# A change to a kernel

A Trainium2 kernel in raw Bass. Each change is traced through the code before it is run; then its result is given, and at the end why.

## The kernel

This version passes the check below. Parts that the changes do not touch are left out, as marked.

~~~python
from contextlib import ExitStack
import concourse.bass as bass
from concourse import mybir
F32 = mybir.dt.float32
BF16 = mybir.dt.bfloat16
I32 = mybir.dt.int32
U32 = mybir.dt.uint32
ALU = mybir.AluOpType
ACT = mybir.ActivationFunctionType
AX = mybir.AxisListType.X
P = 128
def flamingo_block(
    nc: bass.Bass,
    x: bass.AP,
    ctx_in: bass.AP,
    attn_params: bass.AP,
    row_params: bass.AP,
    shared_w: bass.AP,
    routed_w: bass.AP,
    out: bass.AP,
):
    B, S, D = x.shape
    E = routed_w.shape[0]
    H = shared_w.shape[1] // 3
    HJ = H // P
    HALF = B // 2
    SCALE = float(D) ** -0.5
    EPS = 1e-5
    BIG = 3.0e38
    TOP = 2
    TILES = TOP * B * S // P + E - 1
    ROUTE_CONSTS = 6
    ROUND = 1.5 * 2.0 ** (23 + P.bit_length() - 1)
    GROUP = 4
    GROUPS = -(-TILES // GROUP)
    SURE = TOP * B * S // P // GROUP
    PAIR = 2
    PAIRS = -(-TILES // PAIR)
    ROW = D + 1
    UP_RING = 4
    assert S == P and D == P and HALF * P == 512
    with ExitStack() as stack:
        def sb(name, shape, dt=F32):
            return stack.enter_context(nc.sbuf_tensor(name, shape, dt))
        def sem(name):
            return stack.enter_context(nc.semaphore(name))
        bank = [stack.enter_context(nc.psum_tensor(f"bank{i}", [P, 512], F32)) for i in range(8)]
# ... lines 48 to 58 left out
        ident = sb("ident", [P, P])
# ... lines 60 to 70 left out
        qk_w = sb("qk_w", [P, D])
# ... lines 72 to 82 left out
        xnT = sb("xnT", [P, B, S])
# ... lines 84 to 112 left out
        picked_score = sb("picked_score", [P, TOP, B, E])
        gate_raw = sb("gate_raw", [P, TOP * B])
        gates = sb("gates", [P, TOP * B])
        silu_t = sb("silu_t", [P, 2, 512])
        hid = sb("hid", [P, HJ, 512])
        acc = sb("acc", [P, B, D])
        tile_w = sb("tile_w", [P, TILES, 3 * P])
        tile_x = sb("tile_x", [P, TILES, ROW])
        tile_place = sb("tile_place", [P, TILES], U32)
        tile_xT = sb("tile_xT", [P, 3, PAIR * P])
        tile_silu = sb("tile_silu", [P, 2, P])
        tile_hid = sb("tile_hid", [P, 3, P])
        tile_y = sb("tile_y", [P, TILES, D])
        picked_y = sb("picked_y", [P, TOP * B, D])
        gated = sb("gated", [P, B, D])
        part = sb("part", [P, B, D])
        final = sb("final", [P, B, D])
        sorted_x = nc.dram_tensor("sorted_x", [TILES * P, ROW], F32).ap()
        placed_y = nc.dram_tensor("placed_y", [TOP * B * S + TILES * P, D], F32).ap()
        params_loaded = sem("params_loaded")
        rows_loaded = sem("rows_loaded")
        ctx_loaded = [sem(f"ctx_loaded{i}") for i in range(2)]
        x_loaded = [sem(f"x_loaded{i}") for i in range(2)]
        shared_loaded = sem("shared_loaded")
        rows_zeroed = sem("rows_zeroed")
        rows_scattered = sem("rows_scattered")
        tile_x_loaded = [sem(f"tile_x_loaded{g}") for g in range(GROUPS)]
        tile_w_loaded = [sem(f"tile_w_loaded{j}") for j in range(TILES)]
        y_placed = sem("y_placed")
        y_loaded = [sem(f"y_loaded{q}") for q in range(B // 2)]
        chosen_ready = sem("chosen_ready")
        counts_done = sem("counts_done")
        padded_ready = sem("padded_ready")
        ranks_done = sem("ranks_done")
        slot_ready = sem("slot_ready")
        tile_expert_ready = sem("tile_expert_ready")
        tile_turned = sem("tile_turned")
        tile_xT_ready = sem("tile_xT_ready")
        part_ready = sem("part_ready")
        final_ready = sem("final_ready")
        zeroed = sem("zeroed")
        consts_ready = sem("consts_ready")
        ident_ready = sem("ident_ready")
        padding_cleared = sem("padding_cleared")
        padding_ready = sem("padding_ready")
        own_place_ready = sem("own_place_ready")
        copies_ready = sem("copies_ready")
        place_ready = sem("place_ready")
        gated_ready = sem("gated_ready")
        route_consts_ready = sem("route_consts_ready")
# ... lines 163 to 167 left out
        fused_ready = sem("fused_ready")
# ... lines 169 to 178 left out
        xnT_ready = sem("xnT_ready")
# ... lines 180 to 182 left out
        g_done = sem("g_done")
# ... lines 184 to 214 left out
        r_hid_ready = sem("r_hid_ready")
        r_down_done = sem("r_down_done")
        tile_y_ready = sem("tile_y_ready")
        stored = sem("stored")
        block = stack.enter_context(nc.Block())
        x_dram = x.rearrange("b s d -> s b d")
        c_dram = ctx_in.rearrange("b s d -> s b d")
        o_dram = out.rearrange("b s d -> s b d")
        def halves(h):
            return slice(h * HALF, (h + 1) * HALF)
        def tiles(g):
            return slice(GROUP * g, min(GROUP * (g + 1), TILES))
        def tiles_in_pair(p):
            return min(PAIR, TILES - PAIR * p)
        @block.sync
        def _(sp):
            for h in range(2):
                sp.dma_start(x_sb[:, halves(h), :], x_dram[:, halves(h), :]).then_inc(x_loaded[h], 16)
            sp.dma_start(ctx_sb[:, halves(1), :], c_dram[:, halves(1), :]).then_inc(ctx_loaded[1], 16)
            sp.dma_start(shared_sb[:, :], shared_w).then_inc(shared_loaded, 16)
            sp.wait_ge(padding_ready, 1)
            sp.dma_start(sorted_x.rearrange("(j p) d -> p j d", p=P), tile_x[:, :, :]).then_inc(rows_zeroed, 16)
            def load_weights(j):
                e = sp.value_load(tile_expert[0:1, j:j + 1], min_val=0, max_val=E - 1)
                sp.dma_start(tile_w[:, j, :], routed_w[bass.ds(e, 1), :, :].rearrange("e p f -> (e p) f"))\
                  .then_inc(tile_w_loaded[j], 16)
            def load_rows(g):
                sp.dma_start(tile_x[:, tiles(g), :], sorted_x.rearrange("(j p) d -> p j d", p=P)[:, tiles(g), :])\
                  .then_inc(tile_x_loaded[g], 16)
            def more_groups(g):
                if g < GROUPS:
                    with sp.If(count > GROUP * g):
                        if g + 1 < GROUPS:
                            load_rows(g + 1)
                        for j in range(tiles(g).start, tiles(g).stop):
                            load_weights(j)
                        more_groups(g + 1)
                    with sp.Else():
                        sp.wait_ge(y_placed, 16 * GROUP * g)
                else:
                    sp.wait_ge(y_placed, 16 * TILES)
            sp.wait_ge(tile_expert_ready, 2)
            for j in range(GROUP * SURE):
                load_weights(j)
            count = sp.value_load(tile_count[0:1, 0:1], min_val=GROUP * SURE, max_val=TILES)
            sp.wait_ge(rows_scattered, 16 * TOP * B)
            for g in range(SURE + 1):
                load_rows(g)
            more_groups(SURE)
            for q in range(B // 2):
                sp.dma_start(picked_y[:, 4 * q:4 * q + 4, :],
                             placed_y[0:TOP * B * S, :].rearrange("(n s) d -> s n d", s=S)[:, 4 * q:4 * q + 4, :])\
                  .then_inc(y_loaded[q], 16)
            for q in range(B // 2):
                sp.wait_ge(final_ready, q + 1)
                sp.dma_start(o_dram[:, 2 * q:2 * q + 2, :], final[:, 2 * q:2 * q + 2, :]).then_inc(stored, 16)
            sp.wait_ge(stored, 16 * (B // 2))
        @block.gpsimd
        def _(pool):
            pool.memset(ident[:, :], 0.0).then_inc(zeroed, 1)
            pool.wait_ge(zeroed, 1)
            pool.affine_select(out=ident[:, :], in_=ident[:, :], compare_op=ALU.not_equal, fill=1.0,
                               base=0, pattern=[[-1, P]], channel_multiplier=1).then_inc(ident_ready, 1)
            pool.memset(neg_half[:, :], -0.5).then_inc(consts_ready, 1)
            pool.memset(ones_mat[:, :], 1.0).then_inc(consts_ready, 1)
            pool.memset(ones_row[:, :], 1.0).then_inc(consts_ready, 1)
            pool.iota(x2n[:, :, :, D], pattern=[[S, TOP], [TOP * S, B]], base=0, channel_multiplier=1,
                      allow_small_or_imprecise_dtypes=True).then_inc(own_place_ready, 1)
            def inverse_deviation(n, h):
                pool.wait_ge(var_ready, 2 * n + h + 1)
                pool.tensor_tensor(rstd[:, n, halves(h)], var_eps[:, n, halves(h)], neg_half[:, :], ALU.pow)\
                    .then_inc(rstd_ready, 1)
            pool.wait_ge(consts_ready, 3)
# ... lines 288 to 291 left out
            pool.iota(expert_index[:, :], pattern=[[1, E]], base=0, channel_multiplier=0,
                      allow_small_or_imprecise_dtypes=True).then_inc(route_consts_ready, 1)
            pool.iota(tile_start[:, :], pattern=[[P, TILES]], base=0, channel_multiplier=0,
                      allow_small_or_imprecise_dtypes=True).then_inc(route_consts_ready, 1)
            pool.memset(earlier_token[:, :], 1.0).then_inc(zeroed, 1)
            pool.memset(expert_order[:, :, :], 1.0).then_inc(zeroed, 1)
# ... lines 298 to 303 left out
            for h in range(2):
                pool.wait_ge(x_loaded[h], 16)
                pool.tensor_tensor(xb[:, halves(h), :], x_sb[:, halves(h), :],
                                   out_bias[:, None, :].to_broadcast([P, HALF, D]), ALU.add).then_inc(xb_ready, 1)
            pool.memset(tile_x[:, :, :], 0.0).then_inc(padding_cleared, 1)
            pool.wait_ge(padding_cleared, 1)
            pool.iota(tile_x[:, :, D], pattern=[[P, TILES]], base=TOP * B * S, channel_multiplier=1,
                      allow_small_or_imprecise_dtypes=True).then_inc(padding_ready, 1)
            inverse_deviation(1, 0)
            inverse_deviation(1, 1)
            pool.wait_ge(rows_zeroed, 16)
            pool.wait_ge(slot_ready, 1)
            pool.wait_ge(own_place_ready, 1)
            for k in range(TOP):
                for b in range(B):
                    if k == 0:
                        pool.wait_ge(x2n_ready, b + 1)
                    else:
                        pool.wait_ge(copies_ready, 1)
                    pool.indirect_dma_start(sorted_x[:, :], bass.IndirectOffsetOnAxis(slot[:, k * B + b:k * B + b + 1], 0),
                                            x2n[:, k, b, :], None).then_inc(rows_scattered, 16)
            pool.wait_ge(tile_expert_ready, 2)
            count = pool.value_load(tile_count[0:1, 0:1], min_val=GROUP * SURE, max_val=TILES)
            def group(g):
                pool.wait_ge(place_ready, g + 1)
                for j in range(tiles(g).start, tiles(g).stop):
                    pool.wait_ge(tile_y_ready, j + 1)
                    pool.indirect_dma_start(placed_y[:, :], bass.IndirectOffsetOnAxis(tile_place[:, j:j + 1], 0),
                                            tile_y[:, j, :], None).then_inc(y_placed, 16)
            def more_groups(g):
                if g < GROUPS:
                    with pool.If(count > GROUP * g):
                        group(g)
                        more_groups(g + 1)
            for g in range(SURE):
                group(g)
            more_groups(SURE)
        @block.scalar
        def _(act):
            act.dma_start(params[:, :], attn_params).then_inc(params_loaded, 16)
            act.dma_start(ctx_sb[:, halves(0), :], c_dram[:, halves(0), :]).then_inc(ctx_loaded[0], 16)
            act.dma_start(rows[:, :], row_params.to_broadcast([P, D + E + 2])).then_inc(rows_loaded, 16)
            nc.scalar.preload_act_table(ACT.Exp)
            act.wait_ge(wo_turned, 1)
            nc.scalar.copy(woT[:, :], bank[0][:, 0:128]).then_inc(woT_ready, 1)
            act.wait_ge(fused_done, 1)
            nc.scalar.copy(qk_w[:, :], bank[1][:, 0:128]).then_inc(fused_ready, 1)
            nc.scalar.copy(u_col[:, :], bank[1][:, 128:129]).then_inc(fused_ready, 1)
            act.wait_ge(rows_loaded, 16)
            nc.scalar.activation(tanh_g[:, :], gains, ACT.Tanh).then_inc(tanh_ready, 1)
            for h in range(2):
                act.wait_ge(ctx_turned, h + 1)
                nc.scalar.copy(ctxT[:, halves(h), :], bank[2 + h][:, :].rearrange("p (b s) -> p b s", b=HALF)).then_inc(ctxT_ready, 1)
            for h in range(2):
                act.wait_ge(xn_turned, h + 1)
                nc.scalar.copy(xnT[:, halves(h), :], bank[4 + h][:, :].rearrange("p (b s) -> p b s", b=HALF)).then_inc(xnT_ready, 1)
            act.wait_ge(fused_done, 2)
            nc.scalar.copy(vo_w[:, :], bank[6][:, 0:128]).then_inc(vo_w_ready, 1)
            act.wait_ge(tanh_ready, 1)
            nc.scalar.mul(out_bias[:, :], bank[6][:, 128:256], tanh_g[:, 0:1]).then_inc(bias_ready, 1)
            for h in range(2):
                act.wait_ge(neg_ready, h + 1)
                for b in range(HALF):
                    k = HALF * h + b
# ... lines 368 to 371 left out
            for h in range(2):
                act.wait_ge(x2_turned, h + 1)
                nc.scalar.copy(x2T[:, halves(h), :], bank[h][:, :].rearrange("p (b s) -> p b s", b=HALF)).then_inc(x2T_ready, 1)
            act.wait_ge(logits_ready, 1)
            nc.scalar.activation(scores[:, :, :], logits[:, :, :], ACT.Sigmoid).then_inc(sigmoid_ready, 1)
            act.wait_ge(shift_ready, 1)
            def normalise(b):
                nc.scalar.activation(x2n[:, 0, b, 0:D], x2[:, b, :], ACT.Identity, bias=shift[:, b:b + 1],
                                     scale=rstd[:, 1, b:b + 1]).then_inc(x2n_ready, 1)
            def copy_turned(h):
                act.wait_ge(x2n_turned, h + 1)
                nc.scalar.copy(x2nT[:, halves(h), :], bank[h][:, :].rearrange("p (b s) -> p b s", b=HALF)).then_inc(x2nT_ready, 1)
            for b in range(B):
                normalise(b)
                if b == B - 3:
                    copy_turned(0)
            nc.scalar.preload_act_table(ACT.Silu)
            for k in range(2 * HJ):
                act.wait_ge(up_done, k + 1)
                if k >= 2:
                    act.wait_ge(hid_ready, k - 1)
                nc.scalar.activation(silu_t[:, k % 2, :], bank[4 + 2 * (k % 2)][:, :], ACT.Silu).then_inc(silu_ready, 1)
                if k == 0:
                    copy_turned(1)
                    act.wait_ge(x2n_ready, B)
                    nc.scalar.copy(x2n[:, 1, :, 0:D], x2n[:, 0, :, 0:D]).then_inc(copies_ready, 1)
            act.wait_ge(tile_expert_ready, 2)
            count = act.value_load(tile_count[0:1, 0:1], min_val=GROUP * SURE, max_val=TILES)
            def turned(p):
                act.wait_ge(tile_turned, p + 1)
                n = P * tiles_in_pair(p)
                nc.scalar.copy(tile_xT[:, p % 3, 0:n], bank[2 + p % 2][:, 0:n]).then_inc(tile_xT_ready, 1)
            def group(g):
                for j in range(tiles(g).start, tiles(g).stop):
                    act.wait_ge(r_up_done, j + 1)
                    if j >= 2:
                        act.wait_ge(r_hid_ready, j - 1)
                    nc.scalar.activation(tile_silu[:, j % 2, :], bank[4 + j % UP_RING][:, 0:P], ACT.Silu).then_inc(r_silu_ready, 1)
                    if j % PAIR == 0 and j // PAIR + 1 < PAIRS:
                        turned(j // PAIR + 1)
            def more_groups(g):
                if g < GROUPS:
                    with act.If(count > GROUP * g):
                        group(g)
                        more_groups(g + 1)
            turned(0)
            for g in range(SURE):
                group(g)
            more_groups(SURE)
            act.wait_ge(gates_ready, 1)
            for b in range(B):
                act.wait_ge(y_loaded[b // 2], 16)
                nc.scalar.mul(gated[:, b, :], picked_y[:, TOP * b, :], gates[:, b:b + 1]).then_inc(gated_ready, 1)
        @block.vector
        def _(dve):
            def moments(n, src, h):
                for b in range(HALF):
                    k = HALF * h + b
                    nc.vector.bn_stats(stats[:, n, k, :], src[:, k, :]).then_inc(stats_ready, 1)
                for b in range(HALF):
                    k = HALF * h + b
                    dve.wait_ge(stats_ready, B * n + k + 1)
                    nc.vector.bn_aggr(mean_var[:, n, k, :], stats[:, n, k, :]).then_inc(moments_ready, 1)
                dve.wait_ge(moments_ready, B * n + HALF * (h + 1))
                nc.vector.tensor_scalar(var_eps[:, n, halves(h)], mean_var[:, n, halves(h), 1], EPS, None, ALU.add)\
                    .then_inc(var_ready, 1)
            def normalise(n, src, dst, h, ready):
                dve.wait_ge(rstd_ready, 2 * n + h + 1)
                for b in range(HALF):
                    k = HALF * h + b
                    nc.vector.tensor_scalar(dst[:, k, :], src[:, k, :], mean_var[:, n, k, 0:1], rstd[:, n, k:k + 1],
                                            ALU.subtract, ALU.mult).then_inc(ready, 1)
# ... lines 444 to 450 left out
            dve.wait_ge(consts_ready, 3)
            nc.vector.tensor_scalar(bv_mat[:, :], ones_mat[:, :], bv_col, None, ALU.mult).then_inc(bv_ready, 1)
            dve.wait_ge(router_sum_done, 1)
            nc.vector.scalar_tensor_tensor(router_c[:, :], bank[7][:, 0:E], -1.0 / D, rw_sb, ALU.mult, ALU.add)\
                .then_inc(router_ready, 1)
            for h in range(2):
                dve.wait_ge(g_done, h + 1)
                dve.wait_ge(fused_ready, 2)
                nc.vector.tensor_scalar(gT[:, halves(h), :], bank[h][:, :].rearrange("p (b s) -> p b s", b=HALF),
                                        u_col[:, 0:1], None, ALU.add).then_inc(g_ready, 1)
            for h in range(2):
                dve.wait_ge(scores_done, h + 1)
                nc.vector.reduce_max(row_max[:, halves(h)], bank[2 + h][:, :].rearrange("p (b s) -> p b s", b=HALF), AX)\
                    .then_inc(max_ready, 1)
                dve.wait_ge(max_ready, h + 1)
                nc.vector.tensor_scalar(neg_max[:, halves(h)], row_max[:, halves(h)], -SCALE, None, ALU.mult).then_inc(neg_ready, 1)
            for h in range(2):
                dve.wait_ge(vo_done, h + 1)
                nc.vector.tensor_copy(vo[:, halves(h), :], bank[6 + h][:, :].rearrange("p (b s) -> p b s", b=HALF)).then_inc(vo_ready, 1)
                dve.wait_ge(probs_ready, HALF * (h + 1))
                nc.vector.reciprocal(inv_sum[:, halves(h)], row_sum[:, halves(h)]).then_inc(inv_ready, 1)
                dve.wait_ge(tanh_ready, 1)
                dve.wait_ge(inv_ready, h + 1)
                nc.vector.tensor_scalar(coef[:, halves(h)], inv_sum[:, halves(h)], tanh_g[:, 0:1], None, ALU.mult).then_inc(coef_ready, 1)
                dve.wait_ge(probs_turned, h + 1)
                nc.vector.tensor_copy(probsT[:, halves(h), :], bank[4 + h][:, :].rearrange("p (b s) -> p b s", b=HALF)).then_inc(probsT_ready, 1)
            for h in range(2):
                dve.wait_ge(pv_done, h + 1)
# ... lines 479 to 489 left out
            nc.vector.tensor_tensor(logits[:, :, :], bank[2][:, 0:B * E].rearrange("p (b e) -> p b e", b=B),
                                    rstd[:, 1, :, None].to_broadcast([P, B, E]), ALU.mult).then_inc(logits_ready, 1)
            nc.vector.scalar_tensor_tensor(shift[:, :], mean_var[:, 1, :, 0], -1.0, rstd[:, 1, :], ALU.mult, ALU.mult)\
                .then_inc(shift_ready, 1)
            steps = [0]
            def step(ins):
                ins.then_inc(route_step, 1)
                steps[0] += 1
                dve.wait_ge(route_step, steps[0])
# ... lines 499 to 513 left out
            def share(k):
                dve.wait_ge(silu_ready, k + 1)
                if k >= HJ:
                    dve.wait_ge(down_done, k - HJ + 1)
                nc.vector.tensor_tensor(hid[:, k % HJ, :], silu_t[:, k % 2, :], bank[5 + 2 * (k % 2)][:, :], ALU.mult)\
                    .then_inc(hid_ready, 1)
            def add_residual(t):
                dve.wait_ge(down_done, HJ * (t + 1))
                nc.vector.scalar_tensor_tensor(acc[:, halves(t), :], bank[t][:, :].rearrange("p (b s) -> p b s", b=HALF), tanh_g[:, 1:2],
                                               x2[:, halves(t), :], ALU.mult, ALU.add).then_inc(acc_ready, 1)
            def slots():
                dve.wait_ge(counts_done, 1)
# ... lines 526 to 534 left out
                step(nc.vector.tensor_tensor(passed[:, :, :], bank[2][0:1, None, 256 + E:256 + 2 * E].to_broadcast([1, TILES, E]),
                                             tile_start[:, :, None].to_broadcast([1, TILES, E]), ALU.is_le))
                step(nc.vector.reduce_sum(tile_expert_f[:, :], passed[:, :, :], AX))
                nc.vector.tensor_scalar(tile_expert[:, :], tile_expert_f[:, :], float(E - 1), None, ALU.min).then_inc(tile_expert_ready, 1)
                nc.vector.tensor_scalar(tile_count[:, :], bank[2][0:1, 256 + 2 * E - 1:256 + 2 * E], 1.0 / P, None, ALU.mult)\
                    .then_inc(tile_expert_ready, 1)
            def make_gates():
                step(nc.vector.tensor_tensor(picked_score[:, :, :, :].rearrange("p k b e -> p k (b e)"),
                                             onehot[:, :, :, :].rearrange("p k b e -> p k (b e)"),
                                             scores[:, :, :].rearrange("p b e -> p (b e)")[:, None, :].to_broadcast([P, TOP, B * E]), ALU.mult))
                step(nc.vector.reduce_sum(gate_raw[:, :], picked_score[:, :, :, :].rearrange("p k b e -> p (k b) e"), AX))
                nc.vector.tensor_scalar(gates[:, :], gate_raw[:, :], tanh_g[:, 1:2], None, ALU.mult).then_inc(gates_ready, 1)
            slots()
            for k in range(1, 2 * HJ):
                share(k)
                if k == 1:
                    make_gates()
                if k == HJ + 1:
                    add_residual(0)
            add_residual(1)
            dve.wait_ge(tile_expert_ready, 2)
            count = dve.value_load(tile_count[0:1, 0:1], min_val=GROUP * SURE, max_val=TILES)
            def evacuate(j):
                dve.wait_ge(r_down_done, j + 1)
                nc.vector.tensor_copy(tile_y[:, j, :], bank[j % 2][:, 0:D]).then_inc(tile_y_ready, 1)
            def group(g):
                dve.wait_ge(tile_x_loaded[g], 16)
                nc.vector.tensor_copy(tile_place[:, tiles(g)], tile_x[:, tiles(g), D]).then_inc(place_ready, 1)
                for j in range(tiles(g).start, tiles(g).stop):
                    dve.wait_ge(r_silu_ready, j + 1)
                    if j >= 3:
                        dve.wait_ge(r_down_done, j - 2)
                    nc.vector.tensor_tensor(tile_hid[:, j % 3, :], tile_silu[:, j % 2, :], bank[4 + j % UP_RING][:, P:2 * P], ALU.mult)\
                        .then_inc(r_hid_ready, 1)
                    if j == 1:
                        evacuate(0)
                    elif j > 2:
                        evacuate(j - 2)
            def more_groups(g):
                if g < GROUPS:
                    with dve.If(count > GROUP * g):
                        group(g)
                        more_groups(g + 1)
                    with dve.Else():
                        evacuate(GROUP * g - 2)
                        evacuate(GROUP * g - 1)
                else:
                    evacuate(TILES - 2)
                    evacuate(TILES - 1)
            for g in range(SURE):
                group(g)
            more_groups(SURE)
            dve.wait_ge(gates_ready, 1)
            dve.wait_ge(acc_ready, 2)
            for q in range(B // 2):
                dve.wait_ge(y_loaded[q], 16)
                for b in (2 * q, 2 * q + 1):
                    nc.vector.scalar_tensor_tensor(part[:, b, :], picked_y[:, TOP * b + 1, :], gates[:, B + b:B + b + 1], acc[:, b, :],
                                                   ALU.mult, ALU.add).then_inc(part_ready, 1)
                dve.wait_ge(part_ready, 2 * q + 2)
                dve.wait_ge(gated_ready, 2 * q + 2)
                nc.vector.tensor_tensor(final[:, 2 * q:2 * q + 2, :], gated[:, 2 * q:2 * q + 2, :], part[:, 2 * q:2 * q + 2, :], ALU.add)\
                    .then_inc(final_ready, 1)
        @block.tensor
        def _(pe):
            def keep_warm(n):
                for _ in range(n):
                    nc.tensor.transpose(bank[7][:, 0:P], ident[:, :], ident[:, :])
            pe.wait_ge(ident_ready, 1)
            keep_warm(7)
            pe.wait_ge(params_loaded, 16)
            nc.tensor.transpose(bank[0][:, 0:128], wo_sb, ident[:, :]).then_inc(wo_turned, 1)
            nc.tensor.matmul(bank[1][:, 0:128], wq_sb, wk_sb, start=True, stop=True)
            nc.tensor.matmul(bank[1][:, 128:129], wk_sb, bq_col, start=True, stop=True).then_inc(fused_done, 1)
            def turn(dst, src, h, done):
                for b in range(HALF):
                    last = nc.tensor.transpose(dst[:, b * P:(b + 1) * P], src[:, HALF * h + b, :], ident[:, :])
                last.then_inc(done, 1)
            for h in range(2):
                pe.wait_ge(ctx_loaded[h], 16)
                turn(bank[2 + h], ctx_sb, h, ctx_turned)
            for h in range(2):
                pe.wait_ge(xn_ready, HALF * (h + 1))
                turn(bank[4 + h], xn, h, xn_turned)
            nc.tensor.matmul(bank[7][:, 0:E], ones_mat[:, :], rw_sb, start=True, stop=True).then_inc(router_sum_done, 1)
            pe.wait_ge(woT_ready, 1)
            nc.tensor.matmul(bank[6][:, 0:128], wv_sb, woT[:, :], start=True, stop=True)
            pe.wait_ge(bv_ready, 1)
            pe.wait_ge(rows_loaded, 16)
            nc.tensor.matmul(bank[6][:, 128:256], bv_mat[:, :], woT[:, :], start=True, stop=False)
            nc.tensor.matmul(bank[6][:, 128:256], ones_row[:, :], bo_row, start=False, stop=True).then_inc(fused_done, 1)
            pe.wait_ge(fused_ready, 2)
            for h in range(2):
                pe.wait_ge(xnT_ready, h + 1)
                nc.tensor.matmul(bank[h][:, :], qk_w[:, :], xnT[:, halves(h), :], start=True, stop=True).then_inc(g_done, 1)
            for h in range(2):
                pe.wait_ge(g_ready, h + 1)
                for b in range(HALF):
                    k = HALF * h + b
                    last = nc.tensor.matmul(bank[2 + h][:, b * P:(b + 1) * P], gT[:, k, :], ctxT[:, k, :], start=True, stop=True)
                last.then_inc(scores_done, 1)
            pe.wait_ge(vo_w_ready, 1)
            pe.wait_ge(bias_ready, 1)
            pe.wait_ge(router_ready, 1)
            for h in range(2):
                pe.wait_ge(ctxT_ready, h + 1)
                for b in range(HALF):
                    last = nc.tensor.matmul(bank[6 + h][:, b * P:(b + 1) * P], ctxT[:, HALF * h + b, :], vo_w[:, :], start=True, stop=True)
                last.then_inc(vo_done, 1)
            for h in range(2):
                pe.wait_ge(probs_ready, HALF * (h + 1))
                turn(bank[4 + h], probs, h, probs_turned)
            for h in range(2):
                pe.wait_ge(probsT_ready, h + 1)
                pe.wait_ge(vo_ready, h + 1)
                for b in range(HALF):
                    k = HALF * h + b
                    last = nc.tensor.matmul(bank[6 + h][:, b * P:(b + 1) * P], probsT[:, k, :], vo[:, k, :], start=True, stop=True)
                last.then_inc(pv_done, 1)
            for h in range(2):
                pe.wait_ge(x2_ready, HALF * (h + 1))
                turn(bank[h], x2, h, x2_turned)
            for h in range(2):
                pe.wait_ge(x2T_ready, h + 1)
                for b in range(HALF):
                    k = HALF * h + b
                    last = nc.tensor.matmul(bank[2][:, k * E:(k + 1) * E], x2T[:, k, :], router_c[:, :], start=True, stop=True)
            last.then_inc(logits_done, 1)
            keep_warm(12)
            pe.wait_ge(x2n_ready, HALF)
            turn(bank[0], x2n[:, 0, :, 0:D], 0, x2n_turned)
            def count():
                pe.wait_ge(chosen_ready, 1)
                for b in range(B):
                    nc.tensor.matmul(bank[2][0:E, 128:256], chosen[:, b, :], ones_bf[:, :], start=(b == 0), stop=False)
                last = nc.tensor.matmul(bank[2][0:E, 128:256], half_less[:, :], ones_bf[0:1, :], start=False, stop=True)
                last.then_inc(counts_done, 1)
                nc.tensor.matmul(bank[3][:, 0:B * E], earlier_token[:, :], chosen[:, :, :], start=True, stop=False, skip_group_check=True)
                for b in range(B - 1):
                    nc.tensor.matmul(bank[3][:, (b + 1) * E:B * E], ones_bf[:, :],
                                     chosen[:, b:b + 1, :].to_broadcast([P, B - 1 - b, E]), start=False, stop=False,
                                     skip_group_check=True)
            def rank():
                pe.wait_ge(padded_ready, 1)
                nc.tensor.matmul(bank[3][:, 0:B * E].rearrange("p (b e) -> p b e", b=B), padded_count[:, :],
                                 expert_order[:, 0:1, :].to_broadcast([E, B, E]), start=False, stop=True, skip_group_check=True)
                nc.tensor.matmul(bank[2][:, 256:256 + 2 * E], padded_count[:, :], expert_order[:, :, :].rearrange("p a e -> p (a e)"),
                                 start=True, stop=True).then_inc(ranks_done, 1)
            count()
            rank()
            def share_up(k):
                t, j = k // HJ, k % HJ
                if k >= 2:
                    pe.wait_ge(hid_ready, k - 1)
                a = bank[4 + 2 * (k % 2)]
                u = bank[5 + 2 * (k % 2)]
                xt = x2nT[:, halves(t), :]
                pe.wait_ge(x2nT_ready, t + 1)
                nc.tensor.matmul(a[:, :], w1s[:, j * P:(j + 1) * P], xt, start=True, stop=True)
                nc.tensor.matmul(u[:, :], w2s[:, j * P:(j + 1) * P], xt, start=True, stop=True).then_inc(up_done, 1)
            def share_down(k):
                t, j = k // HJ, k % HJ
                pe.wait_ge(hid_ready, k + 1)
                for b in range(HALF):
                    last = nc.tensor.matmul(bank[t][:, b * P:(b + 1) * P], hid[:, j, b * P:(b + 1) * P], w3s[:, j, :],
                                            start=(j == 0 and b == 0), stop=(j == HJ - 1), skip_group_check=True)
                last.then_inc(down_done, 1)
            pe.wait_ge(shared_loaded, 16)
            for k in range(2 * HJ):
                share_up(k)
                if k == 0:
                    pe.wait_ge(x2n_ready, B)
                    turn(bank[1], x2n[:, 0, :, 0:D], 1, x2n_turned)
                if k >= 2:
                    share_down(k - 2)
            share_down(2 * HJ - 2)
            share_down(2 * HJ - 1)
            pe.wait_ge(tile_expert_ready, 2)
            count = pe.value_load(tile_count[0:1, 0:1], min_val=GROUP * SURE, max_val=TILES)
            def turn_tiles(p):
                pe.wait_ge(tile_x_loaded[PAIR * p // GROUP], 16)
                if p >= 2:
                    pe.wait_ge(tile_xT_ready, p - 1)
                for i in range(tiles_in_pair(p)):
                    last = nc.tensor.transpose(bank[2 + p % 2][:, i * P:(i + 1) * P], tile_x[:, PAIR * p + i, 0:D], ident[:, :])
                last.then_inc(tile_turned, 1)
            def up(j):
                pe.wait_ge(tile_w_loaded[j], 16)
                pe.wait_ge(tile_xT_ready, j // PAIR + 1)
                if j >= UP_RING:
                    pe.wait_ge(r_hid_ready, j - UP_RING + 1)
                xt = tile_xT[:, j // PAIR % 3, (j % PAIR) * P:(j % PAIR + 1) * P]
                dst = bank[4 + j % UP_RING]
                nc.tensor.matmul(dst[:, 0:P], tile_w[:, j, 0:P], xt, start=True, stop=True)
                nc.tensor.matmul(dst[:, P:2 * P], tile_w[:, j, P:2 * P], xt, start=True, stop=True).then_inc(r_up_done, 1)
            def down(j):
                pe.wait_ge(r_hid_ready, j + 1)
                if j >= 2:
                    pe.wait_ge(tile_y_ready, j - 1)
                nc.tensor.matmul(bank[j % 2][:, 0:D], tile_hid[:, j % 3, :], tile_w[:, j, 2 * P:3 * P], start=True, stop=True)\
                    .then_inc(r_down_done, 1)
            def group(g):
                for j in range(tiles(g).start, tiles(g).stop):
                    up(j)
                    if j % PAIR == 0 and j // PAIR + 1 < PAIRS:
                        turn_tiles(j // PAIR + 1)
                    if j == 1:
                        pe.wait_ge(acc_ready, 2)
                        down(0)
                    elif j > 2:
                        down(j - 2)
            def more_groups(g):
                if g < GROUPS:
                    with pe.If(count > GROUP * g):
                        group(g)
                        more_groups(g + 1)
                    with pe.Else():
                        down(GROUP * g - 2)
                        down(GROUP * g - 1)
                else:
                    down(TILES - 2)
                    down(TILES - 1)
            turn_tiles(0)
            for g in range(SURE):
                group(g)
            more_groups(SURE)
_INS = ['x', 'ctx_1024']
def kernel(**inputs):
    import numpy as _np
    import concourse.bacc as _bacc
    from concourse import mybir as _mybir
    from concourse.bass_utils import run_bass_kernel_spmd as _run
    nc = _bacc.Bacc("TRN2", target_bir_lowering=False, num_devices=1)
    arrays, args = {}, []
    for name in _INS:
        a = _np.ascontiguousarray(inputs[name])
        arrays[f"in_{name}_dram"] = a
        args.append(nc.dram_tensor(f"in_{name}_dram", a.shape, _mybir.dt.from_np(a.dtype), kind="ExternalInput").ap())
# ... lines 773 to 775 left out
    packed = {
        "attn_params": _np.concatenate([w["xattn_Wo"], w["xattn_Wq"], w["xattn_Wk"], w["xattn_Wv"], w["xattn_bq"][:, None],
                                        w["xattn_bv"][:, None], w["ffn_router_w"]], axis=1),
        "row_params": _np.concatenate([w["xattn_bo"], w["ffn_expert_bias"], _np.asarray(inputs["g_xattn"]),
                                       _np.asarray(inputs["g_ffn"])])[None, :],
        "shared_w": _np.concatenate([w["ffn_shared_w1"][0], w["ffn_shared_w2"][0],
                                     s3.reshape(-1, d, d).transpose(1, 0, 2).reshape(d, -1)], axis=1),
        "routed_w": _np.concatenate([w["ffn_routed_w1"], w["ffn_routed_w2"], w["ffn_routed_w3"]], axis=2),
    }
    for name, a in packed.items():
        arrays[f"in_{name}_dram"] = a
        args.append(nc.dram_tensor(f"in_{name}_dram", a.shape, _mybir.dt.from_np(a.dtype), kind="ExternalInput").ap())
    shape = inputs["x"].shape
    args.append(nc.dram_tensor("out_0_dram", shape, _mybir.dt.float32, kind="ExternalOutput").ap())
# ... lines 790 to 793 left out
~~~

## The check

Each version is built for the chip and then run in the instruction-level simulator with its race detector on. The run must end, and the outputs must be finite and agree with the reference within bounds. A version can fail by a data race, a semaphore race, a deadlock, NaN or inf, wrong values, a read of memory that it has not written, or a refusal by the build. The simulator fills memory that was never written with NaN and refuses most reads of bytes that still belong to an earlier tile. The race detector takes semaphore waits and drains, with what follows from them, as order. Queue order serves between TensorE's matmuls and transposes, except in the row-tile case below; on another engine it does not order a compute instruction's write after an earlier compute instruction's read, whatever the distance. It also counts as data races, when nothing orders them, two engines on one PSUM bank and 32-partition quadrant, reads included; two matmuls from different row tiles of one tiling mode into one bank and quadrant; and two Pool instructions in which different Q7 cores both read or both write the same 16 partitions, the cores being counted from each operand's start partition. A wait on an engine's compute instruction covers its earlier compute instructions. Most reads of SBUF or PSUM bytes last written under another tensor's name are refused, padding included.

## Change 1, to the kernel above

~~~diff
--- before.py
+++ after.py
@@ -136,9 +136,10 @@
         shared_loaded = sem("shared_loaded")
         rows_zeroed = sem("rows_zeroed")
         rows_scattered = sem("rows_scattered")
-        tile_x_loaded = [sem(f"tile_x_loaded{g}") for g in range(GROUPS)]
+        tile_x_loaded = [sem(f"tile_x_loaded{p}") for p in range(PAIRS)]
         tile_w_loaded = [sem(f"tile_w_loaded{j}") for j in range(TILES)]
         y_placed = sem("y_placed")
+        all_placed = sem("all_placed")
         y_loaded = [sem(f"y_loaded{q}") for q in range(B // 2)]
         chosen_ready = sem("chosen_ready")
         counts_done = sem("counts_done")
@@ -224,8 +225,10 @@
             return slice(h * HALF, (h + 1) * HALF)
         def tiles(g):
             return slice(GROUP * g, min(GROUP * (g + 1), TILES))
+        def pair(p):
+            return slice(PAIR * p, min(PAIR * (p + 1), TILES))
         def tiles_in_pair(p):
-            return min(PAIR, TILES - PAIR * p)
+            return pair(p).stop - pair(p).start
         @block.sync
         def _(sp):
             for h in range(2):
@@ -238,29 +241,24 @@
                 e = sp.value_load(tile_expert[0:1, j:j + 1], min_val=0, max_val=E - 1)
                 sp.dma_start(tile_w[:, j, :], routed_w[bass.ds(e, 1), :, :].rearrange("e p f -> (e p) f"))\
                   .then_inc(tile_w_loaded[j], 16)
-            def load_rows(g):
-                sp.dma_start(tile_x[:, tiles(g), :], sorted_x.rearrange("(j p) d -> p j d", p=P)[:, tiles(g), :])\
-                  .then_inc(tile_x_loaded[g], 16)
+            def load_rows(p):
+                sp.dma_start(tile_x[:, pair(p), :], sorted_x.rearrange("(j p) d -> p j d", p=P)[:, pair(p), :])\
+                  .then_inc(tile_x_loaded[p], 16)
             def more_groups(g):
                 if g < GROUPS:
                     with sp.If(count > GROUP * g):
-                        if g + 1 < GROUPS:
-                            load_rows(g + 1)
+                        for p in range(GROUP * g // PAIR + 1, min(GROUP * (g + 1) // PAIR + 1, PAIRS)):
+                            load_rows(p)
                         for j in range(tiles(g).start, tiles(g).stop):
                             load_weights(j)
                         more_groups(g + 1)
-                    with sp.Else():
-                        sp.wait_ge(y_placed, 16 * GROUP * g)
-                else:
-                    sp.wait_ge(y_placed, 16 * TILES)
             sp.wait_ge(tile_expert_ready, 2)
             for j in range(GROUP * SURE):
                 load_weights(j)
             count = sp.value_load(tile_count[0:1, 0:1], min_val=GROUP * SURE, max_val=TILES)
             sp.wait_ge(rows_scattered, 16 * TOP * B)
-            for g in range(SURE + 1):
-                load_rows(g)
             more_groups(SURE)
+            sp.wait_ge(all_placed, 1)
             for q in range(B // 2):
                 sp.dma_start(picked_y[:, 4 * q:4 * q + 4, :],
                              placed_y[0:TOP * B * S, :].rearrange("(n s) d -> s n d", s=S)[:, 4 * q:4 * q + 4, :])\
@@ -324,20 +322,24 @@
                                             x2n[:, k, b, :], None).then_inc(rows_scattered, 16)
             pool.wait_ge(tile_expert_ready, 2)
             count = pool.value_load(tile_count[0:1, 0:1], min_val=GROUP * SURE, max_val=TILES)
-            def group(g):
-                pool.wait_ge(place_ready, g + 1)
-                for j in range(tiles(g).start, tiles(g).stop):
-                    pool.wait_ge(tile_y_ready, j + 1)
-                    pool.indirect_dma_start(placed_y[:, :], bass.IndirectOffsetOnAxis(tile_place[:, j:j + 1], 0),
-                                            tile_y[:, j, :], None).then_inc(y_placed, 16)
-            def more_groups(g):
-                if g < GROUPS:
-                    with pool.If(count > GROUP * g):
-                        group(g)
-                        more_groups(g + 1)
-            for g in range(SURE):
-                group(g)
-            more_groups(SURE)
+            def place(j):
+                pool.wait_ge(place_ready, j // PAIR + 1)
+                pool.wait_ge(tile_y_ready, j + 1)
+                pool.indirect_dma_start(placed_y[:, :], bass.IndirectOffsetOnAxis(tile_place[:, j:j + 1], 0),
+                                        tile_y[:, j, :], None).then_inc(y_placed, 16)
+            def more_tiles(j):
+                if j < TILES:
+                    with pool.If(count > j):
+                        place(j)
+                        more_tiles(j + 1)
+                    with pool.Else():
+                        pool.wait_ge(y_placed, 16 * j)
+                else:
+                    pool.wait_ge(y_placed, 16 * TILES)
+            for j in range(GROUP * SURE):
+                place(j)
+            more_tiles(GROUP * SURE)
+            pool.sem_inc(all_placed, 1)
         @block.scalar
         def _(act):
             act.dma_start(params[:, :], attn_params).then_inc(params_loaded, 16)
@@ -397,6 +399,10 @@
                     nc.scalar.copy(x2n[:, 1, :, 0:D], x2n[:, 0, :, 0:D]).then_inc(copies_ready, 1)
             act.wait_ge(tile_expert_ready, 2)
             count = act.value_load(tile_count[0:1, 0:1], min_val=GROUP * SURE, max_val=TILES)
+            act.wait_ge(rows_scattered, 16 * TOP * B)
+            for p in range(GROUP * SURE // PAIR + 1):
+                act.dma_start(tile_x[:, pair(p), :], sorted_x.rearrange("(j p) d -> p j d", p=P)[:, pair(p), :])\
+                    .then_inc(tile_x_loaded[p], 16)
             def turned(p):
                 act.wait_ge(tile_turned, p + 1)
                 n = P * tiles_in_pair(p)
@@ -558,9 +564,11 @@
                 dve.wait_ge(r_down_done, j + 1)
                 nc.vector.tensor_copy(tile_y[:, j, :], bank[j % 2][:, 0:D]).then_inc(tile_y_ready, 1)
             def group(g):
-                dve.wait_ge(tile_x_loaded[g], 16)
-                nc.vector.tensor_copy(tile_place[:, tiles(g)], tile_x[:, tiles(g), D]).then_inc(place_ready, 1)
                 for j in range(tiles(g).start, tiles(g).stop):
+                    if j % PAIR == 0:
+                        p = j // PAIR
+                        dve.wait_ge(tile_x_loaded[p], 16)
+                        nc.vector.tensor_copy(tile_place[:, pair(p)], tile_x[:, pair(p), D]).then_inc(place_ready, 1)
                     dve.wait_ge(r_silu_ready, j + 1)
                     if j >= 3:
                         dve.wait_ge(r_down_done, j - 2)
@@ -597,11 +605,11 @@
                     .then_inc(final_ready, 1)
         @block.tensor
         def _(pe):
-            def keep_warm(n):
+            def keep_warm(n, spare=7):
                 for _ in range(n):
-                    nc.tensor.transpose(bank[7][:, 0:P], ident[:, :], ident[:, :])
+                    nc.tensor.transpose(bank[spare][:, 0:P], ident[:, :], ident[:, :])
             pe.wait_ge(ident_ready, 1)
-            keep_warm(7)
+            keep_warm(13)
             pe.wait_ge(params_loaded, 16)
             nc.tensor.transpose(bank[0][:, 0:128], wo_sb, ident[:, :]).then_inc(wo_turned, 1)
             nc.tensor.matmul(bank[1][:, 0:128], wq_sb, wk_sb, start=True, stop=True)
@@ -616,6 +624,10 @@
             for h in range(2):
                 pe.wait_ge(xn_ready, HALF * (h + 1))
                 turn(bank[4 + h], xn, h, xn_turned)
+            pe.wait_ge(fused_ready, 2)
+            for h in range(2):
+                pe.wait_ge(xnT_ready, h + 1)
+                nc.tensor.matmul(bank[h][:, :], qk_w[:, :], xnT[:, halves(h), :], start=True, stop=True).then_inc(g_done, 1)
             nc.tensor.matmul(bank[7][:, 0:E], ones_mat[:, :], rw_sb, start=True, stop=True).then_inc(router_sum_done, 1)
             pe.wait_ge(woT_ready, 1)
             nc.tensor.matmul(bank[6][:, 0:128], wv_sb, woT[:, :], start=True, stop=True)
@@ -623,10 +635,6 @@
             pe.wait_ge(rows_loaded, 16)
             nc.tensor.matmul(bank[6][:, 128:256], bv_mat[:, :], woT[:, :], start=True, stop=False)
             nc.tensor.matmul(bank[6][:, 128:256], ones_row[:, :], bo_row, start=False, stop=True).then_inc(fused_done, 1)
-            pe.wait_ge(fused_ready, 2)
-            for h in range(2):
-                pe.wait_ge(xnT_ready, h + 1)
-                nc.tensor.matmul(bank[h][:, :], qk_w[:, :], xnT[:, halves(h), :], start=True, stop=True).then_inc(g_done, 1)
             for h in range(2):
                 pe.wait_ge(g_ready, h + 1)
                 for b in range(HALF):
@@ -660,7 +668,7 @@
                     k = HALF * h + b
                     last = nc.tensor.matmul(bank[2][:, k * E:(k + 1) * E], x2T[:, k, :], router_c[:, :], start=True, stop=True)
             last.then_inc(logits_done, 1)
-            keep_warm(12)
+            keep_warm(16, 3)
             pe.wait_ge(x2n_ready, HALF)
             turn(bank[0], x2n[:, 0, :, 0:D], 0, x2n_turned)
             def count():
@@ -712,7 +720,7 @@
             pe.wait_ge(tile_expert_ready, 2)
             count = pe.value_load(tile_count[0:1, 0:1], min_val=GROUP * SURE, max_val=TILES)
             def turn_tiles(p):
-                pe.wait_ge(tile_x_loaded[PAIR * p // GROUP], 16)
+                pe.wait_ge(tile_x_loaded[p], 16)
                 if p >= 2:
                     pe.wait_ge(tile_xT_ready, p - 1)
                 for i in range(tiles_in_pair(p)):
@@ -754,6 +762,7 @@
                 else:
                     down(TILES - 2)
                     down(TILES - 1)
+            keep_warm(10)
             turn_tiles(0)
             for g in range(SURE):
                 group(g)
~~~

### Trace

Step 1, the hunks in order.
- Semaphores: `tile_x_loaded` goes from one per group to one per pair; `all_placed` is new.
- Helpers: `pair(p)` is added and `tiles_in_pair` is rewritten.
- SP: `load_rows` works on pairs; the loop over `SURE + 1` groups and the `y_placed` waits go; `all_placed` is waited on.
- Pool: `place(j)` and `more_tiles(j)` replace groups; `y_placed` waits and `sem_inc(all_placed, 1)` are added.
- ACT: waits for `rows_scattered`, then issues the loads of the first pairs of `tile_x`.
- DVE: `tile_place` is copied per pair, with one `place_ready` each.
- PE: `keep_warm` takes a bank; counts are 13, 16 on bank 3 and 10 on bank 7; the `g` matmuls into banks 0 and 1 move ahead of the router sum; `turn_tiles` waits per pair.

Step 2, sizes. The assert gives S = D = 128 and HALF = 4, so B = 8. TILES = 16 + E - 1 and SURE = 16 // 4 = 4. E is not printed; E = 8 is taken as an example: TILES = 23, GROUPS = 6, PAIRS = 12. The new semaphores number 6 + 1. The core has 256, of which some are reserved; the printed names with 23 weight semaphores and 12 row semaphores, plus the gaps, come to less.

Step 3, is every pair loaded exactly once? ACT runs `range(GROUP * SURE // PAIR + 1)` = 0..8, tiles 0 to 17. SP at g = 4 (count > 16) runs range(9, min(11, 12)) = 9, 10. At g = 5 (count > 20) it runs range(11, min(13, 12)) = 11, which is tile 22 alone. No overlap and no gap. For other E, group g loads pairs 2g+1 and 2g+2 clipped at PAIRS, which continues from 2*4 = 8.

Step 4, does a consumer want a pair that its branch does not load? PE turns ahead: j = 0 turns pair 1, j = 14 turns pair 8 (ACT's last), j = 16 turns 9, j = 18 turns 10 (loaded at g = 4), j = 20 turns 11; j = 22 has 12 < 12 false. DVE takes pairs 8 and 9 in group 4 and 10 and 11 in group 5. Each is loaded under the same `count > GROUP * g` condition.

Step 5, may ACT's loads overwrite `tile_x` too early? Earlier uses are Pool's memset and iota and SP's DMA from `tile_x` into `sorted_x`. Pool runs `pool.wait_ge(rows_zeroed, 16)` before any scatter, and ACT waits `rows_scattered` at 16 * 16 = 256, the total of all sixteen scatters. So ACT's write follows the zeroing DMA and the scatters of `sorted_x`. The Trainium skill's DMA page says that only the full completion count shows the data has landed; 256 is that full count. SP's remaining loads keep their own `rows_scattered` wait.

Step 6, can ACT's new wait close a cycle? The scatters need `slot_ready` from DVE's `slots()`, `x2n_ready` up to 8 and `copies_ready`. ACT gives the last two before this point, and `slots()` precedes `share(1)` on DVE, so it cannot depend on the later ACT code. PE's `turn_tiles(0)` waits for ACT's load, and ACT waits `tile_turned` only in `turned(p)`, after issuing the loads. No cycle.

Step 7, `tile_place`. DVE at j = 0, 2, 4, ... waits `tile_x_loaded[p]` and copies columns 2p and 2p+1; `place_ready` reaches p + 1. Pool for j = 0 waits 1, j = 7 waits 4, j = 15 waits 8, j = 22 waits 12. Columns under a running placement are not rewritten, since pairs are disjoint. A two-column write by DVE beside a DMA reading other columns touches other bytes.

Step 8, Pool's tail. With count = 16: places 0..15, then Else waits `y_placed` at 256, all that was issued. With count = 17: place(16) needs `place_ready` 9 and `tile_y_ready` 17; DVE ran all of group 4 and its Else at g = 5 evacuates 18 and 19, so 17 arrives. Else at j = 17 waits 272, again the total. With count = 23 the last branch waits 368. Each threshold equals everything issued, so no partial set of increments meets it.

Step 9, are unplaced tiles needed? Old code placed whole groups, the new only j < count. `tile_count` is the last cumulative padded count over P, so the rows of tiles at or past count are padding whose place is at or past `TOP * B * S`. SP reads only `placed_y[0:TOP * B * S]`, every row of which belongs to a real token in an earlier tile.

Step 10, the removed SP waits. They guarded the `picked_y` loads. `sp.wait_ge(all_placed, 1)` stands in. Could `sem_inc` fire before the scatters land? A sequencer increment is no completion signal for earlier work, which the Trainium skill's PSUM page warns of with a trailing nop. Here the increment follows Pool's own wait for the full `y_placed` in every branch, so it is ordered by that wait.

Step 11, the moved `g` matmuls. They now precede `pe.wait_ge(woT_ready, 1)`. Does bank 0 get overwritten while ACT copies `woT`? ACT's order is the `woT` copy, then the two copies that raise `fused_ready`. PE waits `fused_ready` 2, which covers ACT's earlier `woT` copy and both bank 1 reads. Suspicion closed.

Step 12, a cycle from the move? PE needs `xnT_ready` 2; ACT raises it after `xn_turned`, before its wait on `fused_done` 2. DVE waits `router_sum_done` before `g_done`, and PE issues both without waiting for `g_ready` between. `bv_ready` precedes that DVE wait. Lines 444 to 450 are left out, but `xn_ready` 8 was already required ahead of the router sum.

Step 13, `keep_warm(16, 3)`. Last users of bank 3 were DVE's row max and ACT's probabilities for h = 1 (its lines partly left out). PE already waited `probs_ready` 8, and ACT had waited `neg_ready` 2, which follows the row max. The next write is the counting matmul with `start=True`, which clears the bank's bits; columns 0 to B*E are what that group fills.

Step 14, `keep_warm(10)` on bank 7. Bank 7 holds `u` for odd k. `share_down(2 * HJ - 1)` waits `hid_ready` 2*HJ, so DVE's last read is over. The next use is up(3), on PE itself with `start=True`. The first `keep_warm(13)` stays on bank 7 before any reader, after `ident_ready`.

Step 15, weighing. No fault was found. The riskiest new access is ACT's load into `tile_x`, closed by `act.wait_ge(rows_scattered, 16 * TOP * B)`; next is the bank 0 write, closed by `pe.wait_ge(fused_ready, 2)`. What remains open is the builder's handling of `sem_inc` and the left-out lines. The forecast is a pass.

Verdict before the run: it passes the check (chance of passing: 88 in 100).

### Result

The version passed the check.

## Why change 1 passed

A near version failed with a data race:

~~~text
RaceCondition: Single-core race (core 0)
READ(sorted_x) without proper synchronization with prior op WRITE(sorted_x) that updates rows_zeroed to 16, but this READ only waited on rows_zeroed >= 0. Both are SDMA packets (numbered per (queue, engine) ring, over the whole run, in the order their producers registered them): prior is packets on HWDGE queue of SP (qSPDynamicHW) engines 0,1,2,3,4,5,6,7,8,9,10,11,12,13,14,15 (#4 on engine 0); current is packets on HWDGE queue of SP (qSPDynamicHW) engines 0,1,2,3,4,5,6,7,8,9,10,11,12,13,14,15 (#21 on engine 0): same ring (engine 0), but no packet from #4 up to (not including) #21 carries DMB,  [cut]
[cut]
~~~

From that version to this one (the hunks that bear on the fault; 8 others are left out):

~~~diff
--- before.py
+++ after.py
@@ -239,24 +242,22 @@
                 sp.dma_start(tile_w[:, j, :], routed_w[bass.ds(e, 1), :, :].rearrange("e p f -> (e p) f"))\
                   .then_inc(tile_w_loaded[j], 16)
-            def load_rows(g):
-                sp.dma_start(tile_x[:, tiles(g), :], sorted_x.rearrange("(j p) d -> p j d", p=P)[:, tiles(g), :])\
-                  .then_inc(tile_x_loaded[g], 16)
+            def load_rows(p):
+                sp.dma_start(tile_x[:, pair(p), :], sorted_x.rearrange("(j p) d -> p j d", p=P)[:, pair(p), :])\
+                  .then_inc(tile_x_loaded[p], 16)
             def more_groups(g):
                 if g < GROUPS:
                     with sp.If(count > GROUP * g):
-                        if g + 1 < GROUPS:
-                            load_rows(g + 1)
+                        for p in range(GROUP * g // PAIR + 1, min(GROUP * (g + 1) // PAIR + 1, PAIRS)):
+                            load_rows(p)
                         for j in range(tiles(g).start, tiles(g).stop):
                             load_weights(j)
                         more_groups(g + 1)
-                    with sp.Else():
-                        sp.wait_ge(y_placed, 16 * GROUP * g)
-                else:
-                    sp.wait_ge(y_placed, 16 * TILES)
             sp.wait_ge(tile_expert_ready, 2)
             for j in range(GROUP * SURE):
                 load_weights(j)
             count = sp.value_load(tile_count[0:1, 0:1], min_val=GROUP * SURE, max_val=TILES)
+            sp.wait_ge(rows_scattered, 16 * TOP * B)
             more_groups(SURE)
+            sp.wait_ge(all_placed, 1)
             for q in range(B // 2):
                 sp.dma_start(picked_y[:, 4 * q:4 * q + 4, :],
~~~

The easiest place to break was SP's later row loads. The change moves the first `tile_x` loads to ACT, but `load_rows(p)` inside SP's `more_groups` still reads `sorted_x`. SP itself wrote `sorted_x` with the zeroing DMA (`rows_zeroed`), and Pool then scatters into it.

What orders those reads is `sp.wait_ge(rows_scattered, 16 * TOP * B)` before `more_groups(SURE)`. Pool runs `pool.wait_ge(rows_zeroed, 16)` before any scatter, so the full 256 also covers the zeroing. ACT's own wait orders only ACT's loads.

The near version lacked SP's wait; its ACT code is not printed. Its message names a READ of `sorted_x` against the WRITE that raises `rows_zeroed`, both on `qSPDynamicHW`, with the read having waited for `rows_zeroed >= 0`. The read is likely the first `load_rows(g + 1)` in SP's branch. The added SP wait is the differing line that answers it; the pair split and `all_placed` do not.

The deciding rule, from the Trainium skill's DMA page and matched by the message, is that sharing a queue does not order a DMA that reads bytes after an earlier DMA that writes them, and only the full completion count shows that data has landed. On a chip the near version could load zeroed or half-scattered rows (not run).

The trace in hindsight. The forecast was right. Step 5 decided it: its closing words, "SP's remaining loads keep their own `rows_scattered` wait", name the guard that the near version lacked. Step 15 ranked ACT's copy of that wait as the riskiest place, while the near run broke on SP's.

Recounted: 16 scatters give 256; pairs 0 to 8 on ACT, 9 and 10 at g = 4, 11 at g = 5 for E = 8; 16 * 17 = 272; 16 * 23 = 368. Step 4's last sentence is false as worded: ACT loads pair 8 under no condition, and pair 10 is loaded under `count > 16` but taken by DVE under `count > 20`. This is harmless, since every load's condition holds whenever its consumer's does.

Step 2 took E = 8 as an example. Step 9 leans on left-out lines for the padded counts, step 13 on ACT's left-out probability lines. The pass settles for the checker that `sem_inc` builds and runs, and that the moved matmuls and the warm-up on bank 3 race with nothing.

To carry over, as a rule: when some loads of a DRAM buffer move to another engine's queue, check that each queue still reading it is ordered after the last writers' full count, for instance by its own wait for that count, or for an increment that another engine makes after its own wait for that count (as `all_placed` here); neither the other engine's wait alone nor sharing the writer's queue orders them.
